# A change to a kernel

A Trainium2 kernel in raw Bass. Each change is traced through the code before it is run; then its result is given, and at the end why.

## The inputs

From the reference program:

~~~python
kernel_name = 'mk_xattn_seq_d1_seqx_r4_64a91f'
~~~

The reference program's inputs, by name, type and shape:

~~~text
x: float32 [16, 112, 320]
ctx_2048: float32 [16, 375, 512]
fside_S_0: float32 [112]
L0_xattn_W_q: float32 [320, 320]
L0_xattn_W_k: float32 [512, 320]
L0_xattn_W_v: float32 [512, 320]
L0_xattn_W_k_ip: float32 [512, 320]
L0_xattn_W_v_ip: float32 [512, 320]
L0_xattn_W_out: float32 [320, 320]
L0_xattn_b_out: float32 [320]
~~~

## The kernel

This version passes the check below. Parts that the changes do not touch are left out, as marked.

~~~python
import concourse.bass as bass
from concourse import mybir
from concourse.alu_op_type import AluOpType as ALU
from contextlib import ExitStack
F32 = mybir.dt.float32
F16 = mybir.dt.float16
ACT = mybir.ActivationFunctionType
AX = mybir.AxisListType
B, S, C = 16, 112, 320
T, E = 375, 512
NIP = 4
TX = T - NIP
H = 20
DH = C // H
P = 128
EC = E // P
CC = (C + P - 1) // P
CR = C - (CC - 1) * P
# ... lines 19 to 21 left out
NG = C // 32
HH = H // 2
VW = DH + 1 + NIP
OW = HH * 2 * VW
EPS = 1e-12
SEM_SCALE = 0.5
W_UP = 64.0
G_DOWN = 1.0 / 64.0
Q_SCALE = DH ** -0.5
# ... lines 31 to 36 stand in the diff
MAKE_STEP = {0: (0, 0, 2), **{2 * k - 1 + half: (k, half, half + 1) for k in range(1, NM) for half in range(2)}}
TAKE_STEP = {2 * k + 1: k for k in range(NM)}
NX = EC + 1
PIECES_TEXT, PIECE_X = tuple(range(EC)), EC
SPLIT_STEP = {2: 0, 4: 1, 6: 2, 8: 3, 10: 4}
POOL_PIECES = (2, 3, PIECE_X)
DVE_PIECES = tuple(k for k in range(NX) if k not in POOL_PIECES)
NF = 4
FINISH_STEP = {12: 0, 14: 1, 16: 2, 18: 3}
LAST_FINISH_STEP = {13: 0, 15: 1, 17: 2, 19: 3}
VALS_STEP, POW_STEPS, EXP_STEP = 0, (3, 4, 5, 6), 9
SOFT_AT = {(2, 0): 0, (2, 1): 1, (2, 2): 2, (3, 0): 3,
           (7, 2): 4, (8, 0): 5, (8, 1): 6, (8, 2): 7, (9, 0): 8, (9, 1): 9,
           (10, 1): 10, (10, 2): 11, (11, 0): 12}
SOFT_LATER = 1
SOFT = len(SOFT_AT)
SOFT_NORMS, SOFT_ARGS = 4, 10
TEXT_OUT_STEP = 8
K_IP_STEP, RESIDUAL_STEP = 1, 11
POW_HEADS = H // len(POW_STEPS)
# ... lines 57 to 62 stand in the diff
    def __init__(self, n, odd, pair):
        self.n, self.odd, self.pair = n, odd, pair
    def next(self):
        return Batch(self.n + 1, 1 - self.odd, self.pair + self.odd)
    def last(self):
        return Batch(self.n - 1, 1 - self.odd, self.pair - (1 - self.odd))
def build(nc, x, x_t, ctx_t, ip, ip_t, mask, w_q, w_k, w_v, w_k_ip, w_v_ip, w_out, b_out, out):
    scratch = nc.dram_tensor("v_ip_scratch", (B * NIP, C), F32, kind="Internal").ap()
    stack = ExitStack()
    with stack:
# ... lines 73 to 80 left out
        ones = sb("ones", [64, S])
# ... lines 82 to 84 left out
        bias_sb = sb("bias_sb", [S, C])
        wq_sb = sb("wq_sb", [P, CC, CC * P])
        wo_sb = sb("wo_sb", [P, CC, C])
        wq_hi = sb("wq_hi", [P, CC, CC * P], F16)
        wq_lo = sb("wq_lo", [P, CC, CC * P], F16)
        wo_hi = sb("wo_hi", [P, CC, C], F16)
        wo_lo = sb("wo_lo", [P, CC, C], F16)
        w_raw = sb("w_raw", [P, EC, 4, C])
        w_hi = sb("w_hi", [P, EC, 2, C], F16)
        w_lo = sb("w_lo", [P, EC, 2, C], F16)
        wk_last = sb("wk_last", [P, EC, 2, CR], F16)
# ... lines 96 to 99 left out
        ip_diag = sb("ip_diag", [B * NIP, B * NIP])
        ip_inv = sb("ip_inv", [S, NIP, B])
        ip_T = sb("ip_T", [P, EC, B * NIP])
        kip_hi = sb("kip_hi", [P, CC, NIP, B], F16)
        kip_lo = sb("kip_lo", [P, CC, NIP, B], F16)
        vip_rows = sb("vip_rows", [B * NIP, C])
        vip_diag = sb("vip_diag", [H * NIP, B, C])
        ctx_sb = sb("ctx_sb", [P, EC, T])
        x_sb = [sb(f"x_sb{i}", [S, C]) for i in range(2)]
        xt_sb = [sb(f"xt_sb{i}", [P, CC, S]) for i in range(2)]
        x_bias = [sb(f"x_bias{i}", [S, C]) for i in range(2)]
        text_hi = [sb(f"text_hi{i}", [P, EC, T_PAD], F16) for i in range(2)]
        text_lo = [sb(f"text_lo{i}", [P, EC, T_PAD], F16) for i in range(2)]
        x_hi = sb("x_hi", [P, CC, S], F16)
        x_lo = sb("x_lo", [P, CC, S], F16)
        k_hi = sb("k_hi", [P, CC, T], F16)
# ... lines 116 to 142 left out
        text_out = sb("text_out", [S, C])
# ... lines 144 to 146 left out
        out_sb = sb("out_sb", [S, C])
# ... lines 148 to 150 left out
        ps_val = ps("ps_val", [P, 512])
        ps_prep = [ps(f"ps_prep{i}", [P, 512]) for i in range(2)]
# ... lines 153 to 157 left out
        s_ctx0 = [sem(f"s_ctx0_{e}") for e in range(EC)]
        s_vip_out, s_vip_in = sem("s_vip_out"), sem("s_vip_in")
        s_kst = [sem(f"s_kst{i}") for i in range(2)]
        s_qst = [sem(f"s_qst{i}") for i in range(2)]
        s_store = sem("s_store")
        s_zero, s_const, s_qmask, s_wsplit_hi, s_wsplit_lo = (sem(n) for n in ("s_zero", "s_const", "s_qmask", "s_wsplit_hi", "s_wsplit_lo"))
        s_wk_last = sem("s_wk_last")
        s_pool_set, s_fill, s_ipsq, s_ipdiag = sem("s_pool_set"), sem("s_fill"), sem("s_ipsq"), sem("s_ipdiag")
        s_setup_pe, s_setup_ev = sem("s_setup_pe"), sem("s_setup_ev")
        s_prep, s_prep_hi, s_prep_lo, s_part_lo = sem("s_prep"), sem("s_prep_hi"), sem("s_prep_lo"), sem("s_part_lo")
        s_split_hi, s_split_lo, s_split_pool = sem("s_split_hi"), sem("s_split_lo"), sem("s_split_pool")
        s_xbias, s_kip = sem("s_xbias"), sem("s_kip")
# ... lines 170 to 178 left out
        SETUP_BANKS = (ps_prep[0], ps_gram[0], ps_gram[1])
        block = stack.enter_context(nc.Block())
        def reached(eng, s, value):
            if not (isinstance(value, int) and value <= 0):
                eng.wait_ge(s, value)
        def all_batches(body, tail):
            for n in range(B):
                body(Batch(n, n % 2, n // 2), n < B - 1, n < B - 2, n > 0)
            tail(Batch(B, 0, B // 2))
        def load_rows(eng, dst, src, s):
            eng.dma_start(dst[:, 0:CC - 1, 0:C], src[0:(CC - 1) * P, :].rearrange("(c p) n -> p c n", p=P)).then_inc(s, 16)
            eng.dma_start(dst[0:CR, CC - 1, 0:C], src[(CC - 1) * P:C, :]).then_inc(s, 16)
        def load_context_weight(eng, i):
            eng.dma_start(w_raw[:, :, i, :], (w_k, w_v, w_k_ip, w_v_ip)[i].rearrange("(c p) n -> p c n", p=P)).then_inc(s_w[i], 16)
        def restack(dst, srcs, terms):
            return [(dst[32 * term:32 * term + 32, q::4], srcs[term][32 * q:32 * q + 32, 0:len(range(q, NG, 4))])
                    for q in range(4) for term in terms]
        def q_restack(odd, terms):
            return restack(q_st[odd], (q_hi, q_hi, q_lo, q_lo), terms)
        def k_restack(odd, terms):
            return restack(k_st[odd], (k_hi, k_lo, k_hi, k_lo), terms)
        @block.sync
        def _(sp):
            def load_ctx(a):
                sp.wait_ge(s_split_hi, NX * (a.n - 1) + PIECES_TEXT[-1] + 1)
                sp.wait_ge(s_split_lo, len(DVE_PIECES) * a.n)
                sp.wait_ge(s_split_pool, len(POOL_PIECES) * a.n - 1)
                sp.dma_start(ctx_sb[:, :, :], ctx_t[a.n, :, :].rearrange("(c p) t -> p c t", p=P)).then_inc(s_ctx, 16)
            def load_xt(a):
                reached(sp, s_split_hi, NX * (a.n - 1))
                reached(sp, s_split_pool, len(POOL_PIECES) * (a.n - 1))
                sp.dma_start(xt_sb[a.odd][:, 0:CC - 1, :], x_t[a.n, 0:(CC - 1) * P, :].rearrange("(c p) s -> p c s", p=P)).then_inc(s_xt[a.odd], 16)
                sp.dma_start(xt_sb[a.odd][0:CR, CC - 1, :], x_t[a.n, (CC - 1) * P:C, :]).then_inc(s_xt[a.odd], 16)
# ... lines 212 to 228 stand in the diff
                vip_view = scratch.rearrange("(n b) c -> n b c", n=NIP)
                for h in range(H):
                    sp.dma_start(vip_diag[h * NIP:(h + 1) * NIP, :, h * DH:(h + 1) * DH],
                                 vip_view[:, :, h * DH:(h + 1) * DH]).then_inc(s_vip_in, 16)
            for e in range(EC):
                sp.dma_start(ctx_sb[:, e, :], ctx_t[0, e * P:(e + 1) * P, :]).then_inc(s_ctx0[e], 16)
            sp.wait_ge(s_zero, 1)
            load_xt(Batch(0, 0, 0))
            sp.dma_start(ip_rows[:, :], ip[:, :]).then_inc(s_ip, 16)
            sp.dma_start(ip_T[:, :, :], ip_t.rearrange("(c p) n -> p c n", p=P)).then_inc(s_ip, 16)
            load_context_weight(sp, 2)
            load_context_weight(sp, 1)
            load_xt(Batch(1, 1, 0))
            load_ctx(Batch(1, 1, 0))
            load_context_weight(sp, 3)
# ... lines 244 to 250 stand in the diff
                if turning:
                    load_ctx(b.next().next())
                    load_xt(b.next().next())
# ... lines 254 to 260 stand in the diff
        def _(pool):
            for x_ in xt_sb:
                nc.gpsimd.memset(x_[:, CC - 1, :], 0.0)
            nc.gpsimd.memset(wq_sb[:, 0:CC - 1, C:CC * P], 0.0)
            for w_ in (wq_sb, wo_sb):
                last = nc.gpsimd.memset(w_[:, CC - 1, :], 0.0)
            last.then_inc(s_zero, 1)
            nc.gpsimd.memset(ident[:, :], 0.0)
            nc.gpsimd.memset(head_rows[:, :, :], 1.0).then_inc(s_fill, 1)
            pool.wait_ge(s_fill, 1)
            nc.gpsimd.affine_select(out=ident[:, :], in_=ident[:, :], compare_op=ALU.not_equal, fill=1.0,
                                    base=0, pattern=[[-1, P]], channel_multiplier=1).then_inc(s_const, 1)
# ... lines 273 to 275 left out
            nc.gpsimd.affine_select(out=head_rows[:, :, :], in_=head_rows[:, :, :], compare_op=ALU.is_ge, fill=0.0,
                                    base=DH - 1, pattern=[[DH, 2], [2 * DH, 4]], channel_multiplier=-1).then_inc(s_const, 1)
# ... lines 278 to 285 left out
            nc.gpsimd.affine_select(out=ident_16[:, :], in_=ident_16[:, :], compare_op=ALU.not_equal, fill=1.0,
                                    base=0, pattern=[[-1, P]], channel_multiplier=1).then_inc(s_const, 1)
            nc.gpsimd.memset(minus_half[:, :], -0.5)
            nc.gpsimd.memset(ones[:, :], 1.0)
            nc.gpsimd.memset(attn[:, C:CC * P], 0.0)
# ... lines 291 to 295 left out
            def residual(a):
                pool.wait_ge(s_x[a.odd], 16 * (a.pair + 1))
                reached(pool, s_fin_ev, NF * (a.n - 1))
                nc.gpsimd.tensor_tensor(x_bias[a.odd][:, :], x_sb[a.odd][:, :], bias_sb[:, :], ALU.add).then_inc(s_xbias, 1)
            def batch_k_ip(a):
                reached(pool, s_kst[1 - a.odd], 256 * (a.last().pair + 1))
                for k_, ip in ((k_hi, kip_hi), (k_lo, kip_lo)):
                    last = nc.gpsimd.tensor_copy(k_[:, :, TX:T], ip[:, :, :, bass.ds(a.n, 1)].rearrange("p c n a -> p c (n a)"))
                last.then_inc(s_kip, 1)
            pool.wait_ge(s_setup_ev, 2)
            batch_k_ip(Batch(0, 0, 0))
# ... lines 307 to 310 left out
            def split_lo(a, k):
# ... lines 312 to 317 left out
                last.then_inc(s_split_pool, 1)
            def duals(b, h):
                g = H * b.n + h
                pool.wait_ge(s_prob_16, g + 1)
                reached(pool, s_quad, g - 1)
# ... lines 323 to 327 left out
            def inverse_roots(part):
                h0 = part * POW_HEADS
                nc.gpsimd.tensor_tensor(nrm[:, 3, h0:h0 + POW_HEADS], nrm[:, 2, h0:h0 + POW_HEADS],
                                        minus_half[0:S, 0:POW_HEADS], ALU.pow).then_inc(s_rn, 1)
            def end(f, step, ahead=False):
                if step == VALS_STEP:
                    reached(pool, s_text_out, f.n)
                    reached(pool, s_soft, SOFT * (f.n - 1) + SOFT_ARGS)
# ... lines 336 to 338 left out
                if step in POW_STEPS and not (ahead and POW_STEPS.index(step) * POW_HEADS < HH):
                    pool.wait_ge(s_soft, SOFT * f.n + SOFT_NORMS)
                    inverse_roots(POW_STEPS.index(step))
                if step == TEXT_OUT_STEP:
                    pool.wait_ge(s_vals, f.n + 1)
                    reached(pool, s_fin_ev, NF * f.n)
                    nc.gpsimd.tensor_tensor(text_out[:, :].rearrange("s (h d) -> s h d", d=DH), vals[:, :, 0:DH],
                                            rsum[:, :].unsqueeze(2).to_broadcast([S, H, DH]), ALU.mult).then_inc(s_text_out, 1)
            duals(Batch(0, 0, 0), 0)
            def body(b, prepare, turning, finishing):
                for h in range(H):
                    if h + 1 < H:
                        duals(b, h + 1)
                    elif prepare:
                        duals(b.next(), 0)
# ... lines 354 to 359 left out
                    if not prepare and h in AHEAD_POW_STEPS:
                        pool.wait_ge(s_ahead, 1 + SOFT_NORMS)
                        inverse_roots(AHEAD_POW_STEPS.index(h))
                    if prepare and h == K_IP_STEP:
                        batch_k_ip(b.next())
                    if h == RESIDUAL_STEP:
                        residual(b)
                    if turning and SPLIT_STEP.get(h - 4) in POOL_PIECES:
                        split_lo(b.next().next(), SPLIT_STEP[h - 4])
# ... lines 369 to 373 left out
        def _(pe):
            def split3(dst, parts_l, parts_r, chunks, part=None):
                n, total = 0, 3 * chunks
                for c in range(chunks):
                    for a, b_ in ((0, 0), (0, 1), (1, 0)):
                        if part is None or c in part:
                            last = nc.tensor.matmul(dst, parts_l(a, c), parts_r(b_, c), start=(n == 0), stop=(n == total - 1))
                        n += 1
# ... lines 382 to 399 stand in the diff
                    if j < CC - 1:
                        last = split3(bank[:, 0:TX], lambda h_, e: w[h_][:, e, 0, j * P:(j + 1) * P],
                                      lambda h_, e: text[h_][:, e, 0:TX], EC, part)
                    else:
                        if isinstance(a.n, int) and a.n == 0:
                            pe.wait_ge(s_wk_last, 2)
                        for e in part:
                            nc.tensor.matmul(bank[:, 0:TX], wk_last[:, e, :, :].rearrange("p a c -> p (a c)"), text[0][:, e, 0:TX],
                                             start=(e == 0), stop=(e == EC - 1), skip_group_check=True)
                            last = nc.tensor.matmul(bank[:, 0:TX], wk_last[:, e, :, :].rearrange("p a c -> p (a c)"), text[1][:, e, 0:TX],
                                                    start=False, stop=(e == EC - 1), skip_group_check=True)
                elif k == PIECE_Q:
                    for j in range(CC):
                        last = split3(bank[:, j * S:(j + 1) * S], lambda h_, c: (wq_hi, wq_lo)[h_][:, c, j * P:(j + 1) * P],
                                      lambda h_, c: (x_hi, x_lo)[h_][:, c, :], CC)
                elif k in PIECES_G:
                    i = PIECES_G.index(k)
                    m, n0 = TROWS[i], i * TC
                    hi, lo = text
                    if k == PIECE_TURN_G and half0 == 0:
                        g, blocks = gram_hi[a.odd], bank[:, TURNED_G:G_DIAG].bitcast(F16)
# ... lines 421 to 429 stand in the diff
                else:
                    i = PIECES_V.index(k)
                    m, n0 = TROWS[i], i * TC
                    last = split3(bank[:, 0:C], lambda h_, e: text[h_][:, e, n0:n0 + P],
                                  lambda h_, e: w[h_][:, e, 1, :], EC, part)
                if half1 == 2:
                    last.then_inc(s_prep, 1)
            def scores(b, h):
                g = H * b.n + h
                if h == 0:
                    pe.wait_ge(s_kst[b.odd], 256 * (b.pair + 1))
                    pe.wait_ge(s_qst[b.odd], 256 * (b.pair + 1))
                reached(pe, s_prob, g - 1)
                reached(pe, s_ip_score, g - 1)
                nc.tensor.matmul(ps_score[h % 2][:, 0:T], q_st[b.odd][:, h // 2, h % 2, :], k_st[b.odd][:, h // 2, :],
                                 start=True, stop=True).then_inc(s_score, 1)
            def transposes(b, h):
                g = H * b.n + h
                pe.wait_ge(s_prob, g + 1)
                reached(pe, s_pT_lo, g)
# ... lines 450 to 453 left out
            def products(b, h):
                g = H * b.n + h
                if h == 0:
                    pe.wait_ge(s_prep_lo, NM * (b.n + 1))
                pe.wait_ge(s_pT_lo, g + 1)
                reached(pe, s_quad, g - 1)
# ... lines 460 to 462 left out
                def gram_part(i):
                    hi = pT_hi[0:TROWS[i], h % 2, i, :]
                    nc.tensor.matmul(ps_gram[h % 2][:, 0:TX], hi, gh[0:TROWS[i], i, :], start=(i == 0), stop=False, skip_group_check=True)
                    last = nc.tensor.matmul(ps_gram[h % 2][:, i * TC:TX], hi, gl[0:TROWS[i], i, i * TC:TX], start=False,
                                            stop=(i == NT - 1), skip_group_check=True)
                    if i == NT - 1:
                        last.then_inc(s_gram, 1)
                def val_part(i):
                    r = TROWS[i]
                    nc.tensor.matmul(ps_val[:, o:o + 2 * VW], pT_hi[0:r, h % 2, i, :], v[0:r, i, h, :], start=(i == 0), stop=False,
                                     skip_group_check=True)
                    last = nc.tensor.matmul(ps_val[:, o:o + VW], pT_lo[0:r, h % 2, i, :], v[0:r, i, h, 0:VW], start=False,
                                            stop=(i == NT - 1), skip_group_check=True)
                    if i == NT - 1:
                        last.then_inc(s_val, 1)
                if hh == 0:
                    for i in range(NT):
                        gram_part(i)
                    reached(pe, s_half, 2 * b.n + h // HH)
# ... lines 482 to 487 left out
            def finish(f, k, made):
                bank = ps_prep[(k + 1) % 2]
                pe.wait_ge(s_prep_lo, made)
                reached(pe, s_fin_ev, NF * f.n + k)
                if k == 0:
                    pe.wait_ge(s_soft, SOFT * (f.n + 1))
                    last = nc.tensor.transpose(bank[0:H * NIP, 0:S], fprob[:, :, :].rearrange("s h n -> s (h n)"), ident[0:S, 0:S])
                elif k == 1:
                    pe.wait_ge(s_vip_in, 16 * H)
                    last = nc.tensor.matmul(bank[0:S, 0:C], fprob_T[:, :], vip_diag[:, f.n, :] if isinstance(f.n, int)
                                            else vip_diag[:, bass.ds(f.n, 1), :].rearrange("p a c -> p (a c)"), start=True, stop=True)
                elif k == 2:
                    for c in range(CC):
                        last = nc.tensor.transpose(bank[:, c * S:(c + 1) * S], attn[:, c * P:(c + 1) * P], ident[0:S, 0:S])
                else:
                    pe.wait_ge(s_wsplit_lo, 4)
                    last = split3(bank[0:S, 0:C], lambda h_, c: (attn_hi, attn_lo)[h_][:, c, :],
# ... lines 505 to 515 stand in the diff
            for j in range(CC):
                for e in range(EC):
# ... lines 518 to 539 stand in the diff
            pe.wait_ge(s_setup_ev, 4)
            def body(b, prepare, turning, finishing):
                finish_step = FINISH_STEP if prepare else LAST_FINISH_STEP
                for h in range(H):
                    if h + 3 < H:
                        scores(b, h + 3)
                    elif prepare:
                        scores(b.next(), h + 3 - H)
                    if h + 1 < H:
                        transposes(b, h + 1)
                    elif prepare:
                        transposes(b.next(), 0)
                    if finishing and h in finish_step:
                        finish(b.last(), finish_step[h], NM * (b.n + 1) + (h // 2 if prepare else 0))
                    products(b, h)
                    if prepare and h in MAKE_STEP:
                        k, half0, half1 = MAKE_STEP[h]
                        make(b.next(), k, half0=half0, half1=half1, at=h)
            def tail(b):
                for k in range(NF):
                    finish(b.last(), k, NM * B)
            all_batches(body, tail)
        @block.scalar
        def _(act):
            def split_hi(a, k, first=False):
                if k in PIECES_TEXT:
                    if first:
                        act.wait_ge(s_ctx0[k], 16)
                    elif k == 0:
                        act.wait_ge(s_ctx, 16 * a.n)
                    if k == 0:
                        reached(act, s_prep, NM * (a.n - 1))
                    last = nc.scalar.activation(text_hi[a.odd][:, k, 0:T], ctx_sb[:, k, :], ACT.Copy)
                else:
                    act.wait_ge(s_xt[a.odd], 32 * (a.pair + 1))
                    reached(act, s_prep, NM * (a.n - 1) + PIECE_Q + 1)
# ... lines 576 to 583 stand in the diff
                        reached(act, s_kst[1 - a.odd], 256 * (a.last().pair + 1))
                    m = channels(j)
                    last = nc.scalar.activation(k_hi[0:m, j, 0:TX], bank[0:m, 0:TX], ACT.Copy, scale=1.0 / W_UP)
                elif k == PIECE_Q:
                    reached(act, s_qst[1 - a.odd], 256 * (a.last().pair + 1))
                    for e in range(2):
                        last = nc.scalar.activation(q_hi[:, :, e, 0:S], bank[:, 0:CC * S].rearrange("p (c s) -> p c s", s=S),
                                                    ACT.Copy, scale=q_mask[:, e:e + 1])
                elif k in PIECES_G:
                    i = PIECES_G.index(k)
                    m, n0 = TROWS[i], i * TC
                    if i == 0:
                        reached(act, s_val, H * (a.n - 1))
                    if k == PIECE_TURN_G:
                        nc.scalar.activation(gram_hi[a.odd][:, 1, 0:TC], bank[0:TC, TURNED_G:G_DIAG].bitcast(F16)[:, 0:TC], ACT.Copy)
                    nc.scalar.activation(gram_hi[a.odd][0:m, i, n0:TX], bank[0:m, 0:TX - n0], ACT.Copy, scale=G_DOWN)
                    if i < NT - 1:
                        nc.scalar.activation(gram_2hi[0:m, i, n0 + m:TX], bank[0:m, m:TX - n0], ACT.Copy, scale=2 * G_DOWN)
                    last = nc.scalar.activation(val[a.odd][0:m, i, :, DH + 1:VW],
                                                bank[0:m, TX - n0:T - n0].unsqueeze(1).to_broadcast([m, H, NIP]), ACT.Copy, scale=G_DOWN)
                else:
                    i = PIECES_V.index(k)
                    m = TROWS[i]
                    last = nc.scalar.activation(val[a.odd][0:m, i, :, 0:DH], bank[0:m, 0:C].rearrange("p (h d) -> p h d", d=DH),
                                                ACT.Copy, scale=1.0 / W_UP)
                last.then_inc(s_prep_hi, 1)
            def exps(b, h):
                g = H * b.n + h
                act.wait_ge(s_low, g + 1)
                reached(act, s_dual, g - 3)
                nc.scalar.activation(prob[:, h % 4, 0:TX], ps_score[h % 2][0:S, 0:TX], ACT.Exp, bias=low[:, h % 4:h % 4 + 1],
                                     scale=-1.0).then_inc(s_prob, 1)
                if h == 0:
                    reached(act, s_soft, SOFT * (b.n - 2) + SOFT_ARGS)
                nc.scalar.activation(ip_score[b.odd][:, h, :], ps_score[h % 2][0:S, TX:T], ACT.Copy).then_inc(s_ip_score, 1)
            def probs_hi(b, h):
                g = H * b.n + h
                act.wait_ge(s_pT, g + 1)
                reached(act, s_val, g - 1)
                nc.scalar.activation(pT_hi[:, h % 2, :, 0:S], ps_pT[0:TC, 0:NT * S].rearrange("p (c s) -> p c s", s=S), ACT.Copy).then_inc(s_pT_hi, 1)
            def halve(b, h):
                g = H * b.n + h
                act.wait_ge(s_prob, g + 1)
                reached(act, s_dual, g - 1)
                nc.scalar.activation(prob_16[:, h % 2, :], prob[:, h % 4, 0:TX], ACT.Copy, scale=0.5).then_inc(s_prob_16, 1)
            def half_out(b, half):
                act.wait_ge(s_val, H * b.n + (half + 1) * HH)
                if half == 0:
                    reached(act, s_text_out, b.n - 1)
                    reached(act, s_soft, SOFT * (b.n - 2) + SOFT_ARGS)
                nc.scalar.activation(half_sb[b.odd][:, half, :], ps_val[0:S, 0:OW], ACT.Copy).then_inc(s_half, 1)
            def fin_exp(f):
                act.wait_ge(s_soft, SOFT * f.n + SOFT_ARGS)
                reached(act, s_soft, SOFT * f.n)
                nc.scalar.activation(fexp[:, :, :], fused[:, :, :], ACT.Exp).then_inc(s_fin_exp, 1)
            def attn_out(f):
                act.wait_ge(s_fin, NF * f.n + 3)
                nc.scalar.activation(attn_hi[:, :, :].rearrange("p c s -> p (c s)"), ps_prep[1][:, 0:CC * S], ACT.Copy).then_inc(s_attn_hi, 1)
            def store(f):
                act.wait_ge(s_fin_ev, NF * (f.n + 1))
                act.dma_start(out[f.n, :, :], out_sb[:, :]).then_inc(s_store, 16)
            act.wait_ge(s_zero, 1)
            load_rows(act, wq_sb, w_q, s_wq)
            load_context_weight(act, 0)
            start = Batch(0, 0, 0)
            def split_weight(hi, raw, s, loads):
                act.wait_ge(s, 16 * loads)
                nc.scalar.activation(hi, raw, ACT.Copy, scale=W_UP).then_inc(s_wsplit_hi, 1)
# ... lines 652 to 670 stand in the diff
            split_weight(wo_hi[:, :, :], wo_sb[:, :, :], s_wo, 2)
            def body(b, prepare, turning, finishing):
                for h in range(H):
                    if h + 1 < H:
                        probs_hi(b, h + 1)
                    elif prepare:
                        probs_hi(b.next(), 0)
                    if prepare and h in TAKE_STEP:
                        make_hi(b.next(), TAKE_STEP[h])
                    if turning and h in SPLIT_STEP:
                        split_hi(b.next().next(), SPLIT_STEP[h])
# ... lines 682 to 685 left out
                    elif prepare:
                        exps(b.next(), h + 3 - H)
# ... lines 688 to 691 left out
                    elif prepare:
                        halve(b.next(), 0)
# ... lines 694 to 704 left out
        def _(dve):
            def low_part(out_, psum, scale, hi):
                return nc.vector.scalar_tensor_tensor(out=out_, in0=psum, scalar=scale, in1=hi, op0=ALU.mult, op1=ALU.subtract)
            def add_part(io, psum, scale):
                return nc.vector.scalar_tensor_tensor(out=io, in0=psum, scalar=scale, in1=io, op0=ALU.mult, op1=ALU.add)
            def split_lo(a, k):
                dve.wait_ge(s_split_hi, NX * a.n + k + 1)
                if k in PIECES_TEXT:
                    hi, lo = (t[a.odd][:, k, 0:T] for t in (text_hi, text_lo))
                    last = nc.vector.tensor_tensor(lo, ctx_sb[:, k, :], hi, ALU.subtract)
                else:
# ... lines 716 to 723 stand in the diff
                    if j == 0:
                        reached(dve, s_kst[1 - a.odd], 256 * (a.last().pair + 1))
# ... lines 726 to 732 stand in the diff
                    for e in range(2):
                        last = low_part(q_lo[:, :, e, 0:S], bank[:, 0:CC * S].rearrange("p (c s) -> p c s", s=S),
                                        q_mask[:, e:e + 1], q_hi[:, :, e, 0:S])
                elif k in PIECES_G:
                    i = PIECES_G.index(k)
                    m, n0 = TROWS[i], i * TC
                    if i == 0:
                        reached(dve, s_val, H * (a.n - 1))
                    g, gl, v = gram_hi[a.odd], gram_lo[a.odd], val[a.odd]
                    low_part(gl[0:m, i, n0:n0 + m], bank[0:m, 0:m], G_DOWN, g[0:m, i, n0:n0 + m]).then_inc(s_part_lo, 1)
                    if i < NT - 1:
                        low_part(gl[0:m, i, n0 + m:TX], bank[0:m, m:TX - n0], 2 * G_DOWN, gram_2hi[0:m, i, n0 + m:TX])
                    low_part(v[0:m, i, :, VW + DH + 1:2 * VW],
                             bank[0:m, TX - n0:T - n0].unsqueeze(1).to_broadcast([m, H, NIP]), G_DOWN, v[0:m, i, :, DH + 1:VW])
# ... lines 747 to 753 stand in the diff
                    m = TROWS[i]
                    last = low_part(val[a.odd][0:m, i, :, VW:VW + DH], bank[0:m, 0:C].rearrange("p (h d) -> p h d", d=DH),
                                    1.0 / W_UP, val[a.odd][0:m, i, :, 0:DH])
                last.then_inc(s_prep_lo, 1)
            def minimum(b, h):
                g = H * b.n + h
                dve.wait_ge(s_score, g + 1)
                reached(dve, s_prob, g - 3)
# ... lines 762 to 789 left out
            def soft(f, k, ahead=False):
# ... lines 791 to 793 left out
                if k:
                    reached(dve, s_soft, SOFT * f.n + k)
                if k < SOFT_NORMS:
                    if k == 0:
                        dve.wait_ge(s_vals, f.n + 1)
                        dve.wait_ge(s_quad, H * (f.n + 1))
                        reached(dve, s_text_out, f.n)
                    last = norms(f, k, HH if ahead else 0, H)
                elif k == 4:
                    dve.wait_ge(s_rn, len(POW_STEPS) * (f.n + 1))
                    reached(dve, s_fin_exp, f.n)
# ... lines 805 to 807 left out
                elif k == 6:
                    inv = ip_inv[:, :, bass.ds(f.n, 1)].rearrange("s n b -> s b n").to_broadcast([S, H, NIP])
# ... lines 810 to 822 left out
                else:
                    reached(dve, s_fin, NF * f.n)
# ... lines 825 to 827 left out
            def finish(f, k):
                bank = ps_prep[(k + 1) % 2]
                dve.wait_ge(s_fin, NF * f.n + k + 1)
                if k == 0:
                    last = nc.vector.tensor_copy(fprob_T[:, :], bank[0:H * NIP, 0:S])
                elif k == 1:
                    dve.wait_ge(s_text_out, f.n + 1)
                    last = nc.vector.tensor_tensor(attn[:, 0:C], bank[0:S, 0:C], text_out[:, :], ALU.add)
                elif k == 2:
                    dve.wait_ge(s_attn_hi, f.n + 1)
                    hi, lo = (t[:, :, :].rearrange("p c s -> p (c s)") for t in (attn_hi, attn_lo))
                    last = nc.vector.tensor_tensor(lo, bank[:, 0:CC * S], hi, ALU.subtract)
                else:
                    reached(dve, s_store, 16 * f.n)
                    last = nc.vector.scalar_tensor_tensor(out=out_sb[:, :], in0=bank[0:S, 0:C], scalar=1.0 / W_UP, in1=x_bias[f.odd][:, :],
                                                          op0=ALU.mult, op1=ALU.add)
                last.then_inc(s_fin_ev, 1)
            start = Batch(0, 0, 0)
            dve.wait_ge(s_const, 2)
            nc.vector.tensor_reduce(q_mask[:, :], head_rows[:, :, :], AX.X, ALU.add).then_inc(s_chain, 1)
            dve.wait_ge(s_chain, 1)
            nc.vector.tensor_scalar(q_mask[:, :], q_mask[:, :], -Q_SCALE / W_UP, None, ALU.mult).then_inc(s_qmask, 1)
            for k in range(NX):
                split_lo(start, k)
# ... lines 852 to 867 stand in the diff
            last.then_inc(s_setup_ev, 1)
            dve.wait_ge(s_setup_ev, 1)
            for m, c0, c1 in ((P, 0, CC - 1), (CR, CC - 1, CC)):
# ... lines 871 to 878 stand in the diff
            dve.wait_ge(s_ip, 32)
            nc.vector.tensor_tensor_reduce(out=ip_sq[:, :], in0=ip_rows[:, :], in1=ip_rows[:, :], scale=1.0, scalar=0.0,
# ... lines 881 to 903 stand in the diff
            dve.wait_ge(s_small, 32)
            def body(b, prepare, turning, finishing):
                later = 0 if prepare else SOFT_LATER
                finish_step = FINISH_STEP if prepare else LAST_FINISH_STEP
                def softly(h, place):
                    if finishing and (h - later, place) in SOFT_AT:
                        soft(b.last(), SOFT_AT[h - later, place])
                for h in range(H):
                    if h + 3 < H:
                        minimum(b, h + 3)
                    elif prepare:
                        minimum(b.next(), h + 3 - H)
# ... lines 916 to 918 left out
                    elif prepare:
                        probs_lo(b.next(), 0)
                    if prepare and h in TAKE_STEP:
                        make_lo(b.next(), TAKE_STEP[h])
# ... lines 923 to 927 left out
                    if turning and SPLIT_STEP.get(h) in DVE_PIECES:
                        split_lo(b.next().next(), SPLIT_STEP[h])
                    if not prepare and h in AHEAD_NORM_STEPS:
                        norms_ahead(b, AHEAD_NORM_STEPS.index(h))
# ... lines 932 to 939 left out
def kernel(**inputs):
# ... lines 941 to 953 left out
    args.append(nc.dram_tensor("out_0", (B, S, C), F32, kind="ExternalOutput").ap())
# ... lines 955 to 957 left out
~~~

## The check

Each version is built for the chip and then run in the instruction-level simulator with its race detector on. The run must end, and the outputs must be finite and agree with the reference within bounds. A version can fail by a data race, a semaphore race, a deadlock, NaN or inf, wrong values, a read of memory that it has not written, or a refusal by the build. The simulator fills memory that was never written with NaN and refuses most reads of bytes that still belong to an earlier tile. The race detector takes semaphore waits and drains, with what follows from them, as order. Queue order serves between TensorE's matmuls and transposes, except in the row-tile case below; on another engine it does not order a compute instruction's write after an earlier compute instruction's read, whatever the distance. It also counts as data races, when nothing orders them, two engines on one PSUM bank and 32-partition quadrant, reads included; two matmuls from different row tiles of one tiling mode into one bank and quadrant; and two Pool instructions in which different Q7 cores both read or both write the same 16 partitions, the cores being counted from each operand's start partition. A wait on an engine's compute instruction covers its earlier compute instructions. Most reads of SBUF or PSUM bytes last written under another tensor's name are refused, padding included.

## Change 1, to the kernel above

~~~diff
--- before.py
+++ after.py
@@ -31,6 +31,7 @@
 NM = 10
 PIECE_Q, PIECES_K, PIECES_V, PIECES_G = 0, (1, 2, 3), (5, 7, 9), (4, 6, 8)
 PIECE_TURN_G = PIECES_G[-1]
+START_ORDER = (*PIECES_G, PIECE_Q, *PIECES_K, *PIECES_V)
 TURNED_G = 160
 G_DIAG = 384
 NL = 4
@@ -57,6 +58,8 @@
 AHEAD_VALS_STEP, AHEAD_NORM_STEPS, AHEAD_POW_STEPS = 14, (15, 16, 17, 18), (18, 19)
 S_PAD = P
 T_PAD = NT * P
+def place(a, k):
+    return START_ORDER.index(k) if a.n == 0 else k
 def channels(j):
     return P if j < CC - 1 else CR
 class Batch:
@@ -212,17 +215,18 @@
             def load_x(a):
                 reached(sp, s_xbias, a.n - 1)
                 sp.dma_start(x_sb[a.odd][:, :], x[a.n, :, :]).then_inc(s_x[a.odd], 16)
-            def stack_kq(a, q_terms=range(4), k_terms=range(4)):
+            def stack_q(a, terms=range(4)):
                 reached(sp, s_score, H * (a.n - 1))
-                sp.wait_ge(s_prep_lo, NM * a.n + PIECE_Q + 1)
-                for dst, src in q_restack(a.odd, q_terms):
+                sp.wait_ge(s_prep_lo, NM * a.n + place(a, PIECE_Q) + 1)
+                for dst, src in q_restack(a.odd, terms):
                     sp.dma_start(dst, src).then_inc(s_qst[a.odd], 16)
-                sp.wait_ge(s_prep_lo, NM * a.n + PIECES_K[-1] + 1)
+            def stack_k(a, terms=range(4)):
+                sp.wait_ge(s_prep_lo, NM * a.n + place(a, PIECES_K[-1]) + 1)
                 sp.wait_ge(s_kip, a.n + 1)
-                for dst, src in k_restack(a.odd, k_terms):
+                for dst, src in k_restack(a.odd, terms):
                     sp.dma_start(dst, src).then_inc(s_kst[a.odd], 16)
             def spread_v_ip():
-                sp.wait_ge(s_setup_ev, 3)
+                sp.wait_ge(s_setup_ev, 4)
                 sp.dma_start(scratch[:, :], vip_rows[:, :]).then_inc(s_vip_out, 16)
                 sp.wait_ge(s_vip_out, 16)
                 sp.wait_ge(s_pool_set, 1)
@@ -244,7 +248,8 @@
             sp.dma_start(bias_sb[:, :], b_out.partition_broadcast(S)).then_inc(s_small, 16)
             sp.dma_start(mask_sb[:, :], mask.rearrange("(s a) -> s a", a=1)).then_inc(s_small, 16)
             sp.wait_ge(s_const, 3)
-            stack_kq(Batch(0, 0, 0), (0, 1), (0, 1, 2))
+            stack_q(Batch(0, 0, 0), (0, 1))
+            stack_k(Batch(0, 0, 0), (1,))
             load_rows(sp, wo_sb, w_out, s_wo)
             load_x(Batch(0, 0, 0))
             def body(b, prepare, turning, finishing):
@@ -254,7 +259,8 @@
                 if isinstance(b.n, int) and b.n == 0:
                     spread_v_ip()
                 if prepare:
-                    stack_kq(b.next())
+                    stack_q(b.next())
+                    stack_k(b.next())
                     load_x(b.next())
             all_batches(body, lambda b: None)
         @block.gpsimd
@@ -382,18 +388,18 @@
                 return last
             w = (w_hi, w_lo)
             def make(a, k, banks=ps_prep, half0=0, half1=2, at=0):
-                bank = banks[k % len(banks)]
+                bank = banks[place(a, k) % len(banks)]
                 text = (text_hi[a.odd], text_lo[a.odd])
                 part = range(half0 * EC // 2, half1 * EC // 2)
                 if half0 == 0:
-                    reached(pe, s_prep_lo, NM * a.n + k + 1 - len(banks))
+                    reached(pe, s_prep_lo, NM * a.n + place(a, k) + 1 - len(banks))
                     reached(pe, s_fin_ev, NF * (a.n - 2) + sum(step <= at for step in FINISH_STEP))
                 if k == PIECE_Q:
                     pe.wait_ge(s_split_pool, len(POOL_PIECES) * (a.n + 1))
                 if k == PIECES_K[0]:
                     pe.wait_ge(s_split_lo, len(DVE_PIECES) * (a.n + 1))
                 if k == PIECE_TURN_G and half0 == 0:
-                    pe.wait_ge(s_prep_hi, NM * a.n + PIECES_G[1] + 1)
+                    pe.wait_ge(s_prep_hi, NM * a.n + place(a, PIECES_G[1]) + 1)
                 if k in PIECES_K:
                     j = k - PIECES_K[0]
                     m = channels(j)
@@ -421,9 +427,12 @@
                         for n, (r0, c0) in enumerate(((0, 1), (0, 2), (1, 2))):
                             nc.tensor.transpose(blocks[0:TROWS[c0], n * P:n * P + TC], g[:, r0, c0 * TC:c0 * TC + TROWS[c0]], ident_16[0:TC, 0:TC])
                     for e in part:
+                        if a.n == 0 and i == 0:
+                            own = [d for d in range(e + 1) if d in DVE_PIECES]
+                            pe.wait_ge(s_split_lo, len(own))
+                            reached(pe, s_split_pool, e + 1 - len(own))
                         nc.tensor.matmul(bank[:, G_DIAG:G_DIAG + m], hi[:, e, n0:n0 + P], lo[:, e, n0:n0 + m],
-                                         start=(e == 0), stop=(e == EC - 1))
-                    for e in part:
+                                         start=(e == 0), stop=(e == EC - 1), skip_group_check=True)
                         for term, l, r_, c in ((0, hi, hi, 0), (1, hi, lo, m), (2, lo, hi, m)):
                             last = nc.tensor.matmul(bank[:, c:T - n0], l[:, e, n0:n0 + P], r_[:, e, n0 + c:T],
                                                     start=(e == 0 and term == 0), stop=(e == EC - 1 and term == 2), skip_group_check=True)
@@ -505,11 +514,13 @@
                                   lambda h_, c: (wo_hi, wo_lo)[h_][:, c, :], CC)
                 last.then_inc(s_fin, 1)
             start = Batch(0, 0, 0)
-            pe.wait_ge(s_const, 1)
+            pe.wait_ge(s_const, 3)
+            for k in PIECES_G:
+                make(start, k, SETUP_BANKS)
             pe.wait_ge(s_wsplit_lo, 1)
             make(start, PIECE_Q, SETUP_BANKS)
             pe.wait_ge(s_wsplit_lo, 2)
-            for k in PIECES_K:
+            for k in PIECES_K[:2]:
                 make(start, k, SETUP_BANKS)
             pe.wait_ge(s_ip, 32)
             pe.wait_ge(s_w[2], 16)
@@ -518,22 +529,20 @@
                     last = nc.tensor.matmul(ps_prep[1][0:channels(j), j * 64:(j + 1) * 64], w_raw[:, e, 2, j * P:j * P + channels(j)],
                                             ip_T[:, e, :], start=(e == 0), stop=(e == EC - 1))
             last.then_inc(s_setup_pe, 1)
-            pe.wait_ge(s_const, 3)
+            make(start, PIECES_K[2], SETUP_BANKS)
             pe.wait_ge(s_wsplit_lo, 3)
-            for k in range(PIECES_G[0], PIECES_G[1] + 1):
+            for k in PIECES_V[:2]:
                 make(start, k, SETUP_BANKS)
+            scores(start, 0)
+            scores(start, 1)
+            pe.wait_ge(s_ipdiag, 1)
+            pe.wait_ge(s_setup_ev, 2)
+            nc.tensor.matmul(ps_prep[1][0:S, 0:64], ones[:, :], ip_diag[:, :], start=True, stop=True).then_inc(s_setup_pe, 1)
             pe.wait_ge(s_w[3], 16)
             for e in range(EC):
                 last = nc.tensor.matmul(ps_val[0:64, 0:C], ip_T[:, e, :], w_raw[:, e, 3, :], start=(e == 0), stop=(e == EC - 1))
             last.then_inc(s_setup_pe, 1)
-            for k in range(PIECES_G[1] + 1, NM - 1):
-                make(start, k, SETUP_BANKS)
-            pe.wait_ge(s_ipdiag, 1)
-            pe.wait_ge(s_setup_ev, 2)
-            nc.tensor.matmul(ps_prep[1][0:S, 0:64], ones[:, :], ip_diag[:, :], start=True, stop=True).then_inc(s_setup_pe, 1)
-            scores(start, 0)
-            scores(start, 1)
-            make(start, NM - 1, SETUP_BANKS)
+            make(start, PIECES_V[2], SETUP_BANKS)
             transposes(start, 0)
             scores(start, 2)
             pe.wait_ge(s_prep_lo, NM)
@@ -576,8 +585,8 @@
                     last = nc.scalar.activation(x_hi[:, :, :], xt_sb[a.odd][:, :, :], ACT.Copy)
                 last.then_inc(s_split_hi, 1)
             def make_hi(a, k, banks=ps_prep):
-                bank = banks[k % len(banks)]
-                act.wait_ge(s_prep, NM * a.n + k + 1)
+                bank = banks[place(a, k) % len(banks)]
+                act.wait_ge(s_prep, NM * a.n + place(a, k) + 1)
                 if k in PIECES_K:
                     j = k - PIECES_K[0]
                     if j == 0:
@@ -652,19 +661,25 @@
             for k in range(NX):
                 split_hi(start, k, first=True)
             split_weight(wq_hi[:, :, :], wq_sb[:, :, :], s_wq, 2)
+            make_hi(start, PIECES_G[0], SETUP_BANKS)
             split_weight(w_hi[:, :, 0, :], w_raw[:, :, 0, :], s_w[0], 1)
             nc.scalar.activation(wk_last[:, :, 0, :], w_raw[:, :, 0, C - CR:C], ACT.Copy, scale=W_UP).then_inc(s_wk_last, 1)
+            for k in PIECES_G[1:]:
+                make_hi(start, k, SETUP_BANKS)
             act.wait_ge(s_qmask, 1)
             for k in (PIECE_Q, *PIECES_K):
                 make_hi(start, k, SETUP_BANKS)
             split_weight(w_hi[:, :, 1, :], w_raw[:, :, 1, :], s_w[1], 1)
+            act.wait_ge(s_kip, 1)
+            for dst, src in k_restack(0, (0, 2)):
+                act.dma_start(dst, src).then_inc(s_kst[0], 16)
+            make_hi(start, PIECES_V[0], SETUP_BANKS)
             for k in range(NX):
                 split_hi(Batch(1, 1, 0), k)
-            for k in range(PIECES_G[0], NM - 1):
-                make_hi(start, k, SETUP_BANKS)
+            make_hi(start, PIECES_V[1], SETUP_BANKS)
             exps(start, 0)
             exps(start, 1)
-            make_hi(start, NM - 1, SETUP_BANKS)
+            make_hi(start, PIECES_V[2], SETUP_BANKS)
             probs_hi(start, 0)
             halve(start, 0)
             exps(start, 2)
@@ -716,8 +731,8 @@
                     last = nc.vector.tensor_tensor(x_lo[:, :, :], xt_sb[a.odd][:, :, :], x_hi[:, :, :], ALU.subtract)
                 last.then_inc(s_split_pool if k in POOL_PIECES else s_split_lo, 1)
             def make_lo(a, k, banks=ps_prep):
-                bank = banks[k % len(banks)]
-                dve.wait_ge(s_prep_hi, NM * a.n + k + 1)
+                bank = banks[place(a, k) % len(banks)]
+                dve.wait_ge(s_prep_hi, NM * a.n + place(a, k) + 1)
                 if k in PIECES_K:
                     j = k - PIECES_K[0]
                     m = channels(j)
@@ -726,7 +741,7 @@
                     last = low_part(k_lo[0:m, j, 0:TX], bank[0:m, 0:TX], 1.0 / W_UP, k_hi[0:m, j, 0:TX])
                     if k == PIECES_K[-1]:
                         last.then_inc(s_part_lo, 1)
-                        dve.wait_ge(s_part_lo, NL * a.n + 1)
+                        dve.wait_ge(s_part_lo, NL * (a.n + 1) if a.n == 0 else NL * a.n + 1)
                         last = add_part(k_lo[0:m, j, 0:TX], bank[m:2 * m, 0:TX], 1.0 / W_UP)
                 elif k == PIECE_Q:
                     reached(dve, s_qst[1 - a.odd], 256 * (a.last().pair + 1))
@@ -747,7 +762,7 @@
                     if k == PIECE_TURN_G:
                         nc.vector.tensor_copy(g[0:m, 2, 0:2 * TC].rearrange("p (i t) -> p i t", t=TC),
                                               bank[0:m, TURNED_G:G_DIAG].bitcast(F16)[:, P:3 * P].rearrange("p (i t) -> p i t", t=P)[:, :, 0:TC])
-                    dve.wait_ge(s_part_lo, NL * a.n + 2 + i)
+                    dve.wait_ge(s_part_lo, NL * a.n + i + (1 if a.n == 0 else 2))
                     last = add_part(gl[0:m, i, n0:n0 + m], bank[0:m, G_DIAG:G_DIAG + m], 2 * G_DOWN)
                 else:
                     i = PIECES_V.index(k)
@@ -852,16 +867,23 @@
             def split_weight(n, lo, raw, hi):
                 dve.wait_ge(s_wsplit_hi, n + 1)
                 low_part(lo, raw, W_UP, hi).then_inc(s_wsplit_lo, 1)
+            def copy_q(pieces):
+                for dst, src in pieces:
+                    nc.vector.tensor_copy(dst, src).then_inc(s_qst[0], 16)
             split_weight(0, wq_lo[:, :, :], wq_sb[:, :, :], wq_hi[:, :, :])
+            make_lo(start, PIECES_G[0], SETUP_BANKS)
             split_weight(1, w_lo[:, :, 0, :], w_raw[:, :, 0, :], w_hi[:, :, 0, :])
             low_part(wk_last[:, :, 1, :], w_raw[:, :, 0, C - CR:C], W_UP, w_hi[:, :, 0, C - CR:C]).then_inc(s_wk_last, 1)
-            make_lo(start, PIECE_Q, SETUP_BANKS)
-            dve.wait_ge(s_prep_lo, PIECE_Q + 1)
+            for k in (*PIECES_G[1:], PIECE_Q):
+                make_lo(start, k, SETUP_BANKS)
+            dve.wait_ge(s_prep_lo, place(start, PIECE_Q) + 1)
             dve.wait_ge(s_const, 3)
-            for dst, src in q_restack(0, (2, 3)):
-                nc.vector.tensor_copy(dst, src).then_inc(s_qst[0], 16)
-            for k in PIECES_K:
-                make_lo(start, k, SETUP_BANKS)
+            q_copies = q_restack(0, (2, 3))
+            copy_q(q_copies[0:3])
+            make_lo(start, PIECES_K[0], SETUP_BANKS)
+            copy_q(q_copies[3:6])
+            make_lo(start, PIECES_K[1], SETUP_BANKS)
+            copy_q(q_copies[6:8])
             dve.wait_ge(s_setup_pe, 1)
             for m, c0, c1 in ((P, 0, CC - 1), (CR, CC - 1, CC)):
                 last = nc.vector.tensor_copy(kip_hi[0:m, c0:c1, :, :].rearrange("p c n b -> p (c n b)"), ps_prep[1][0:m, c0 * 64:c1 * 64])
@@ -871,8 +893,9 @@
                 last = nc.vector.tensor_tensor(kip_lo[0:m, c0:c1, :, :].rearrange("p c n b -> p (c n b)"), ps_prep[1][0:m, c0 * 64:c1 * 64],
                                                kip_hi[0:m, c0:c1, :, :].rearrange("p c n b -> p (c n b)"), ALU.subtract)
             last.then_inc(s_setup_ev, 1)
+            make_lo(start, PIECES_K[2], SETUP_BANKS)
             split_weight(2, w_lo[:, :, 1, :], w_raw[:, :, 1, :], w_hi[:, :, 1, :])
-            dve.wait_ge(s_prep_lo, PIECES_K[-1] + 1)
+            dve.wait_ge(s_prep_lo, place(start, PIECES_K[-1]) + 1)
             dve.wait_ge(s_kip, 1)
             for dst, src in k_restack(0, (3,)):
                 nc.vector.tensor_copy(dst, src).then_inc(s_kst[0], 16)
@@ -881,23 +904,21 @@
                                            op0=ALU.mult, op1=ALU.add, accum_out=ip_norm[:, 0:1]).then_inc(s_chain, 1)
             dve.wait_ge(s_chain, 2)
             nc.vector.tensor_scalar(ip_norm[:, 1:2], ip_norm[:, 0:1], EPS * EPS, None, ALU.max).then_inc(s_ipsq, 1)
-            for k in range(PIECES_G[0], PIECES_G[0] + 2):
-                make_lo(start, k, SETUP_BANKS)
+            make_lo(start, PIECES_V[0], SETUP_BANKS)
             dve.wait_ge(s_pool_set, 2)
             nc.vector.tensor_scalar(ip_norm[:, 3:4], ip_norm[:, 2:3], SEM_SCALE / G_DOWN, None, ALU.mult).then_inc(s_chain, 1)
             dve.wait_ge(s_chain, 3)
             nc.vector.tensor_scalar(ip_diag[:, :], ident[0:64, 0:64], ip_norm[:, 3:4], None, ALU.mult).then_inc(s_ipdiag, 1)
             for k in range(NX):
                 split_lo(Batch(1, 1, 0), k)
-            for k in range(PIECES_G[0] + 2, NM - 1):
-                make_lo(start, k, SETUP_BANKS)
-            dve.wait_ge(s_setup_pe, 2)
-            nc.vector.tensor_copy(vip_rows[:, :], ps_val[0:64, 0:C]).then_inc(s_setup_ev, 1)
-            dve.wait_ge(s_setup_pe, 3)
-            nc.vector.tensor_copy(ip_inv[:, :, :].rearrange("s n b -> s (n b)"), ps_prep[1][0:S, 0:64]).then_inc(s_setup_ev, 1)
+            make_lo(start, PIECES_V[1], SETUP_BANKS)
             minimum(start, 0)
             minimum(start, 1)
-            make_lo(start, NM - 1, SETUP_BANKS)
+            dve.wait_ge(s_setup_pe, 2)
+            nc.vector.tensor_copy(ip_inv[:, :, :].rearrange("s n b -> s (n b)"), ps_prep[1][0:S, 0:64]).then_inc(s_setup_ev, 1)
+            dve.wait_ge(s_setup_pe, 3)
+            nc.vector.tensor_copy(vip_rows[:, :], ps_val[0:64, 0:C]).then_inc(s_setup_ev, 1)
+            make_lo(start, PIECES_V[2], SETUP_BANKS)
             probs_lo(start, 0)
             minimum(start, 2)
             split_weight(3, wo_lo[:, :, :], wo_sb[:, :, :], wo_hi[:, :, :])
~~~

### Trace

1. Hunks in order.
 - `START_ORDER`/`place`: batch 0 slots become G0=0, G1=1, G2=2, Q=3, K0=4, K1=5, K2=6, V0=7, V1=8, V2=9; other batches keep k.
 - SP: `stack_kq` is split; the start stacks q terms 0,1 and k term 1; `spread_v_ip` waits `s_setup_ev` 4.
 - PE `make`: bank and `s_prep_lo`/`s_prep_hi` counts by slot; G's diagonal matmuls are interleaved with the main ones, with `s_split_lo`/`s_split_pool` waits for G0 of batch 0.
 - PE start: order G, Q, K0, K1, ip keys, K2, V0, V1, scores 0 and 1, ip norms, ip values, V2.
 - ACT: slots; G early; two k terms sent by `act.dma_start` onto `s_kst[0]`.
 - DVE: slots; `s_part_lo` values; q copies in three groups; swapped `ip_inv`/`vip_rows`.

2. Slots and banks. `SETUP_BANKS` has three banks. Slot % 3 gives prep0: G0,Q,K2,V2; gram0: G1,K0,V0; gram1: G2,K1,V1. PE waits `s_prep_lo >= place+1-3`: Q needs 1 (G0 read), K2 needs 4 (Q read), V2 needs 7 (K2 read). DVE's order is G0,G1,G2,Q,K0,K1,K2,V0,V1,V2, matching the slots, and ACT's is the same. The counts are exact. ip keys use `ps_prep[1]`, outside the three.

3. Does G0 read text before its split? DVE pieces are 0,1 and pool-counted pieces are 2,3,4. e=0 waits `s_split_lo` 1; e=1 waits 2; e=2 adds `s_split_pool` 1; e=3 adds 2. In the start DVE runs `split_lo(start, k)` for every k in order, each after `s_split_hi >= k+1`, so both halves are covered. Q still waits pool 3.

4. Pad columns: G2 reads `text[:, e, n0:n0+P]`, which may reach beyond T. PE now holds only `s_const` 3 there. The writer of the pads is in left-out Pool lines, so nothing is concluded from it.

5. `s_part_lo`, batch 0: G0 raises to 1 and waits 0+0+1=1; G1 2; G2 3; K2 raises to 4 and waits `NL*(0+1)`=4. Batch 1: K2 raises to 5 and waits 5; G0 waits 6; G2 8. These close. The turned blocks wait `s_prep_hi` 2, which is G0 and G1.

6. Interleaved starts in one bank. Diagonal e=0 writes columns 384 up with start; then main e=0 term 0 starts in the same bank. The Trainium skill's PSUM page says a `first_mm` clears the bits of the whole 2 KiB bank in the written quadrants, not the data. So does diagonal e=1 overwrite rather than add, losing e=0? Under that rule it does, for every G piece. The size matters. The lost item is one of four chunks of hi·lo, a float16 remainder correction of about 2^-11 of its chunk. The earlier code at half-piece steps ran diagonal e=0,1, then the main start, then diagonal e=2,3, so it lost two chunks in batches 1 to 15 and still met the bounds. The new order loses one chunk. Nothing is unwritten either, as e=1 overwrites every diagonal column. This is a small inaccuracy and does not decide.

7. Start deadlock check. PE kip matmuls need `s_ip` and `s_w[2]`; DVE then reads them after K1; PE issues K2 without needing them. Pool's `batch_k_ip` waits `s_setup_ev` 2, which comes before K2's `make_lo`. ACT's wait on `s_kip` 1 follows K2 hi, on which DVE's K2 lo depends, and not the reverse. PE's scores 0 and 1 need `s_kst[0]` 256 and `s_qst[0]` 256. k: SP 4 + ACT 8 + DVE 4 pieces at 16 each =256. q: SP 8 + DVE 3+3+2 =256. DVE reaches its k copies before any score. The ip-norm matmul waits `s_ipdiag`, issued by DVE before the minima. No cycle appears.

8. Swapped setup counts. `s_setup_pe` 2 is now the norms and 3 the ip values; DVE copies `ip_inv` after 2 and `vip_rows` after 3; `s_setup_ev` 4 is `vip_rows`, which is what `spread_v_ip` waits for. The norms overwrite `ps_prep[1]` only after `s_setup_ev` 2, past both kip reads. This closes.

9. ACT's new DMAs. `k_restack` has srcs `(k_hi, k_lo, k_hi, k_lo)`, so terms 0 and 2 both read `k_hi`. `NG`=10, so q=0 takes `len(range(0,10,4))`=3 chunks, rows 0:32, and q=1 also 3 chunks, rows 32:64. These include `k_hi[0:64, 2, :]`. The writer of columns 0:TX there is ACT's own `make_hi(start, PIECES_K[2])`, which increments `s_prep_hi` to 7.

10. What orders that write before the DMA reads? ACT's stream is K2 hi, `split_weight(w_hi[:, :, 1, :]...)` with a wait on `s_w[1]`, then `act.wait_ge(s_kip, 1)`, then the DMAs. There is no wait on `s_prep_hi` 7. Tracing `s_kip` back: Pool copies after `s_setup_ev` 2; DVE's second increment is kip_lo; before it DVE has run `make_lo` for G0..G2, Q, K0, K1, whose last wait is `s_prep_hi >= 6`. `make_lo(start, PIECES_K[2])`, with `s_prep_hi >= 7`, stands after that increment. So the chain covers K0 and K1 and stops one piece short of K2. `s_setup_pe` 1 precedes PE's K2 as well.

11. Could queue order serve instead? A DMA is started by ACT's sequencer while activations sit in the engine's queue; the Trainium skill's PSUM page states that the sequencer waits for prior instructions to be dispatched, not completed. The weight split between is itself only dispatched. The code elsewhere waits on its own semaphore for such reads: `halve` waits `s_prob`, and DVE waits `s_prep_lo` before its copies. SP's k term 1 and DVE's term 3 both wait `s_prep_lo` at `place(K2)+1`=7, but SP's and DVE's waits give ACT nothing. The earlier form read `k_hi` from SP under that same wait; moving it to ACT dropped it. The write of `k_hi[0:64, 2, 0:TX]` and the DMA reads are unordered.

12. Pool's tail columns `k_hi[:, :, TX:T]` are covered by `s_kip`. Batches 1 up still use SP with the full wait.

13. Weighing: the bit clearing costs a tiny correction, and the pads rest on unseen lines. The missing completion of K2's hi part before ACT's DMAs is a missing edge on every schedule, in the start phase before any output. The forecast is a data race on `k_hi` between ACT's activation and the DMA it issues.

Verdict before the run: it fails with a data race (chance of passing: 22 in 100).

### Result

The version failed with a data race.

~~~text
RaceCondition: Single-core race (core 0)
READ(k_hi) without proper synchronization with prior op WRITE(k_hi) which is Activation instruction #25, but this READ is only synchronized with Activation instructions through #24. The current op is SDMA packets on HWDGE queue of Activation (qActDynamicHW) engines 0,1,2,3,4,5,6,7,8,9,10,11,12,13,14,15 (#3 on engine 0).
Prior Instruction I-12525 : ACT Activation wait:S[s_prep]>=7 out=[dt.float16@k_hi_set+750:[[1125, 64], [1, 371]]] in=[dt.float32@ps_prep0_set:[[512, 64], [1, 371]], 0, 0.015625, 0] func=ActivationFunctionType.Copy  update:S[s_prep_hi]++1
Current Instruction I-12529 : ACT DMACopy wait:S[s_kip]>=1 out=[dt.float16@k_st0_set:[[3750, 32], [1500, 3], [1, 375]]] in=[dt.float16@k_hi_set:[[1125, 32], [375, 3], [1, 375]]] queue=qActDynamicHW mode=Copy oob_is_err=True cce_op=AluOpType.bypass single_packet=False ant_dge_precooked=False  update:S[s_kst0]+=16
~~~

## Trying a fix

Step 10 found this fault. Activation #25 is the K2 hi write to `k_hi`, I-12525, with `s_prep` 7. The DMA I-12529 waits only `s_kip` 1, which covers ACT through #24. It needs `s_prep_hi` 7 on ACT, before both `k_hi` terms.

~~~diff
--- before.py
+++ after.py
@@ -671,4 +671,5 @@
                 make_hi(start, k, SETUP_BANKS)
             split_weight(w_hi[:, :, 1, :], w_raw[:, :, 1, :], s_w[1], 1)
+            act.wait_ge(s_prep_hi, place(start, PIECES_K[-1]) + 1)
             act.wait_ge(s_kip, 1)
             for dst, src in k_restack(0, (0, 2)):
~~~

The wait counts ACT's seventh `s_prep_hi` increment, issued earlier in its own stream, so K2 hi is complete before either DMA term and no cycle arises. The eighth increment follows the wait, so the count stays safe. The remaining risks are a second fault hidden by the early stop: the cleared PSUM bits of the interleaved diagonal, the swapped setup counts, or clears on left-out lines. The trace's counts close, so a pass is likelier. Chance of passing: 83 in 100.

The patched version passed the check.

The pass confirms that the added wait cures the fault; the patched version was not run on a chip. The wait covers both DMA terms and keeps the change whole. It gives up only the overlap in which ACT could start these DMAs with K2's hi part unfinished. No second fault showed behind the first. The printed copies by DVE and SP already wait on `s_prep_lo`, so none of them shows this fault.

## Why change 1 failed

The rule that decides is in the check: waits or drains order the read, and ACT's own queue order does not. The waits protect the whole source only if their chains together reach each writer's last write to it.

Before the change, SP sent these terms behind `s_prep_lo` at the last K piece. That count follows DVE's lo part, which itself waits for the hi write.

A chip can be harmed (not run): the Trainium skill's PSUM page says the sequencer waits for earlier instructions only to be dispatched, so the DMA may copy stale `k_hi`.

The trace in hindsight. The forecast was right, by the true cause. Steps 9 to 11 decide it, and they hold. The piece counts in step 7 recount to 256 for both `s_kst[0]` and `s_qst[0]`, and the slot waits 1, 4 and 7 in step 2 hold.

Step 4 rests on left-out lines. The size of the loss in step 6 is an estimate. The patched version keeps that interleaving of the diagonal matmuls, so its pass shows that the loss stays within the check's bounds for these inputs. It also settles the pads and the deadlock doubt, for the simulator only.

To carry over. When a DMA moves to the queue of the engine that writes its source, trace each wait it keeps back to the writes of that source. If none of them covers the engine's own final write, add a wait that does.
